# A change to a kernel

A Trainium2 kernel in raw Bass. Each change is traced through the code before it is run; then its result is given, and at the end why.

## The inputs

From the reference program:

~~~python
kernel_name = 'mk_dlrm_tower_d1_rec_r8_1a7abc'
~~~

The reference program's inputs, by name, type and shape:

~~~text
dense_ctx: float32 [512, 16]
ids: int32 [512, 39]
tbl_0: float32 [12500, 16]
tbl_1: float32 [12500, 16]
tbl_2: float32 [1250, 16]
tbl_3: float32 [1250, 16]
tbl_4: float32 [1000, 16]
tbl_5: float32 [1000, 16]
tbl_6: float32 [1250, 16]
tbl_7: float32 [125000, 16]
tbl_8: float32 [12500, 16]
tbl_9: float32 [1250, 16]
tbl_10: float32 [1250, 16]
tbl_11: float32 [1000, 16]
tbl_12: float32 [1250, 16]
tbl_13: float32 [1250, 16]
tbl_14: float32 [125000, 16]
tbl_15: float32 [1000, 16]
tbl_16: float32 [12500, 16]
tbl_17: float32 [1250, 16]
tbl_18: float32 [1250, 16]
tbl_19: float32 [125000, 16]
tbl_20: float32 [125000, 16]
tbl_21: float32 [1250, 16]
tbl_22: float32 [12500, 16]
tbl_23: float32 [12500, 16]
tbl_24: float32 [125000, 16]
tbl_25: float32 [12500, 16]
tbl_26: float32 [12500, 16]
tbl_27: float32 [12500, 16]
tbl_28: float32 [1250, 16]
tbl_29: float32 [125000, 16]
tbl_30: float32 [12500, 16]
tbl_31: float32 [125000, 16]
tbl_32: float32 [1000, 16]
tbl_33: float32 [1000, 16]
tbl_34: float32 [125000, 16]
tbl_35: float32 [1250, 16]
tbl_36: float32 [125000, 16]
tbl_37: float32 [125000, 16]
tbl_38: float32 [12500, 16]
W_top1: float32 [400, 512]
b_top1: float32 [512]
W_top2: float32 [512, 256]
b_top2: float32 [256]
W_top3: float32 [256, 1]
L0_rec_W0: float32 [128, 1521]
L0_rec_b0: float32 [128]
L0_rec_W1: float32 [128, 4992]
L0_rec_b1: float32 [128]
L0_rec_W2: float32 [128, 4992]
L0_rec_b2: float32 [128]
~~~

## The kernel

This version passes the check below.

~~~python
from contextlib import ExitStack
import numpy as np
import concourse.bass as bass
from concourse import mybir
F32 = mybir.dt.float32
F32R = mybir.dt.float32r
I32 = mybir.dt.int32
U32 = mybir.dt.uint32
ALU = mybir.AluOpType
ACT = mybir.ActivationFunctionType
AX = mybir.AxisListType
P = 128
B, F, D, H = 512, 39, 16, 128
FI, FO = 4, -(-F // 4)
FP = FI * FO
F1 = F + 1
CB = P // FI
COLS = CB * D
CHUNKS = B // CB
GB = P // D
GROUPS = CB // GB
R0 = F + 1
K0 = 3 * R0
T0 = (F // 2 + 1 + 2) // 3
COPIES = -(-(2 * R0 + F + 3 * T0) // F)
HID1, HID2, DENSE = 512, 256, 16
XT = 4
W1_PARTS = 3
C_FI, C_B, C_MASK = 0, FI, FI + CB
C_ID = C_MASK + GB
C_ALL = C_ID + P
JB = 4
OWNERS = "ADADAADADA"
BLOCKS = len(OWNERS)
HALF = BLOCKS // 2
NA, ND = OWNERS.count("A"), OWNERS.count("D")
NA0, ND0 = OWNERS[:HALF].count("A"), OWNERS[:HALF].count("D")
YA, YD = 4, 2
assert NA * GROUPS % YA == 0 and ND * GROUPS % YD == 0 and JB * BLOCKS >= F > JB * (BLOCKS - 1)
CHAINS = 2
STEPS = JB * ND
S_HALF = JB * NA0
S_CHAIN = F - STEPS
S_SUM = S_CHAIN + CHAINS
SLOTS = S_SUM + 1
L0_TILES, L0_PRODS = 4, 2
L0_AFTER = ((0, 3), (0, 8), (1, 3), (1, 8), (2, 3), (2, 8), (3, 1))
L0_AFTER_0 = ((1, 3), (1, 6), (1, 9), (2, 2), (2, 5), (2, 8), (3, 1))
LAY_AFTER, X0T_AFTER, G_AFTER = (0, 1), (1, 1), 6
DIAG_AFTER = {0: 0, 2: 1, 4: 2, 6: 3}
def lay_group(prev):
    return 0 if prev else 1
def fields_of(q):
    return range(JB * q, min(JB * q + JB, F))
def slot_of(q):
    return JB * OWNERS[:q].count("A")
def uses_before(i, ring, x):
    if i >= ring:
        return T0 * x + i - ring + 1
    return 0 if isinstance(x, int) and x == 0 else T0 * (x - 1) + range(i, T0, ring)[-1] + 1
def wait_done(engine, semaphore, count):
    if not (isinstance(count, int) and count <= 0):
        engine.wait_ge(semaphore, count)
def build(nc, a):
    ctx = ExitStack()
    with ctx:
        def sb(name, shape, dt=F32):
            return ctx.enter_context(nc.sbuf_tensor(name, shape, dt))
        def ps(name, shape=(P, 512), dt=F32):
            return ctx.enter_context(nc.psum_tensor(name, list(shape), dt))
        def sem(name):
            return ctx.enter_context(nc.semaphore(name))
        const = sb("const", [P, C_ALL])
        rows = sb("rows", [P, CHUNKS, FO], I32)
        first_row = sb("first_row", [P, FO], I32)
        emb = sb("emb", [P, 2, FO * D])
        wide = sb("wide", [P, D, FP])
        x0 = sb("x0", [FP, COLS])
        x0t = sb("x0t", [P, XT, GROUPS * F1])
        w0 = sb("w0", [K0, T0, H])
        w1h = sb("w1h", [P, F * H], F32R)
        w1l = sb("w1l", [P, F * H], F32R)
        w2 = sb("w2", [P, F, H])
        x0a = sb("x0a", [K0, COLS])
        tiles = sb("tiles", [K0, L0_TILES, COLS])
        prod0 = sb("prod0", [K0, L0_PRODS, COLS])
        x1 = sb("x1", [P, COLS])
        x1h = sb("x1h", [P, COLS], F32R)
        x1l = sb("x1l", [P, COLS], F32R)
        prods = sb("prods", [P, H, SLOTS])
        b1 = sb("b1", [P, H])
        chain = sb("chain", [P, CHAINS, H])
        x2t = sb("x2t", [P, GROUPS, H])
        diag = sb("diag", [P, 2, GB, F1])
        gram = sb("gram", [P, F1, B])
        z = sb("z", [P, 2, B])
        wt3 = sb("wt3", [P, HID2 // P])
        bias = sb("bias", [P, 2])
        bias2d = sb("bias2d", [P, 1])
        bt1 = sb("bt1", [P, HID1 // P])
        bt2 = sb("bt2", [P, HID2 // P])
        y = sb("y", [1, B])
        w0ab = gram[0:K0, 0:4, :].rearrange("p j b -> p (j b)")[:, 0:2 * T0 * H].rearrange("p (i n) -> p i n", i=2)
        after = prods[:, :, :].rearrange("p h s -> p (h s)")
        assert SLOTS * H >= 2 * HID1 + HID1 // P * HID2
        wt1 = after[:, 0:2 * HID1].rearrange("p (i n) -> p i n", i=2)
        wt2 = after[:, 2 * HID1:2 * HID1 + HID1 // P * HID2].rearrange("p (i n) -> p i n", i=HID1 // P)
        wt1_0, wt1d, dense = x1[:, :], x0a[0:DENSE, :], tiles[0:DENSE, 0, :]
        h1, h2 = gram[:, 0:4, :], gram[:, 4:6, :]
        scratch = nc.dram_tensor("x0_rows", (CHUNKS, COPIES * F, COLS), F32, kind="Internal").ap()
        acc0, misc = ps("acc0"), ps("misc")
        ya = [ps(f"ya{i}") for i in range(YA)]
        yd = [ps(f"yd{i}") for i in range(YD)]
        ids_in, const_in, w0_in, w1_in, w2_in = (sem(n) for n in ("ids_in", "const_in", "w0_in", "w1_in", "w2_in"))
        bias_in, mlp0_in, mlp_in, out_done = sem("bias_in"), sem("mlp0_in"), sem("mlp_in"), sem("out_done")
        gathered = [sem(f"gathered{i}") for i in range(2)]
        tile_in = [sem(f"tile_in{i}") for i in range(L0_TILES)]
        bias2d_ready = sem("bias2d_ready")
        w0_ready = sem("w0_ready")
        w1h_ready, w1_split = sem("w1h_ready"), sem("w1_split")
        rows_ready = sem("rows_ready")
        ones_ready = sem("ones_ready")
        wide_ready = sem("wide_ready")
        lay_done, x0_ready = sem("lay_done"), sem("x0_ready")
        scratch_in = sem("scratch_in")
        x0a_in = sem("x0a_in")
        prod0_ready, l0_done = sem("prod0_ready"), sem("l0_done")
        x1_ready = sem("x1_ready")
        x1h_front, x1h_back = sem("x1h_front"), sem("x1h_back")
        x1_front, x1_back = sem("x1_front"), sem("x1_back")
        z_sums = sem("z_sums")
        ya_ready, yd_ready = sem("ya_ready"), sem("yd_ready")
        ya_used, yd_used = sem("ya_used"), sem("yd_used")
        sums_done = sem("sums_done")
        x0t_done, x0t_ready = sem("x0t_done"), sem("x0t_ready")
        diag_ready = sem("diag_ready")
        g_done, g_ready = sem("g_done"), sem("g_ready")
        tail_mm, tail_act = sem("tail_mm"), sem("tail_act")
        FRONT, BACK = slice(0, (GROUPS - 1) * P), slice((GROUPS - 1) * P, COLS)
        def chunk_rows(c):
            return scratch[bass.ds(c, 1), :, :].rearrange("c r n -> (c r) n")
        def turned(c):
            return x0t[:, bass.ds(c & (XT - 1), 1), :].rearrange("p c n -> p (c n)")
        def w1_part(i):
            return slice(i * F // W1_PARTS * H, (i + 1) * F // W1_PARTS * H)
        def multiply0(engine, x, i):
            if i == 0:
                engine.wait_ge(x0a_in, 3 * 16 * (x + 1))
            slot = i % L0_TILES
            engine.wait_ge(tile_in[slot], 16 * (x * len(range(slot, T0, L0_TILES)) + i // L0_TILES + 1))
            wait_done(engine, l0_done, uses_before(i, L0_PRODS, x))
            engine.tensor_tensor(prod0[:, i % L0_PRODS, :], tiles[:, slot, :], x0a[:, :],
                                 ALU.mult).then_inc(prod0_ready, 1)
        hid, hid2 = (acc0, ya[0], ya[1], ya[2]), (yd[1], ya[3])
        block = ctx.enter_context(nc.Block())
        @block.sync
        def _(sp):
            def load_layer0(x):
                ready, free = 16 * (x + 1), T0 * x
                if not isinstance(x, int):
                    free = sp.to_reg(free)
                sp.wait_ge(scratch_in, ready)
                wait_done(sp, prod0_ready, free)
                for u in range(3):
                    sp.dma_start(x0a[u * R0:(u + 1) * R0, :], chunk_rows(x)[0:R0, :]).then_inc(x0a_in, 16)
                for i in range(T0):
                    wait_done(sp, prod0_ready, uses_before(i, L0_TILES, x))
                    sp.dma_start(tiles[:, i % L0_TILES, :],
                                 chunk_rows(x)[3 * i:3 * i + K0, :]).then_inc(tile_in[i % L0_TILES], 16)
            sp.dma_start(rows[:, :, :], a["ids"]).then_inc(ids_in, 16)
            sp.dma_start(first_row[:, :], a["first_row"]).then_inc(ids_in, 16)
            sp.dma_start(const[:, :], a["const"]).then_inc(const_in, 16)
            sp.dma_start(w0ab, a["w0ab"]).then_inc(w0_in, 16)
            for i, name in enumerate(("b0", "b2")):
                sp.dma_start(bias[:, i:i + 1], a[name].rearrange("(p o) -> p o", o=1)).then_inc(bias_in, 16)
            sp.dma_start(b1[:, :], a["b1"].rearrange("(o h) -> o h", o=1).to_broadcast([P, H])
                         ).then_inc(bias_in, 16)
            sp.dma_start(w2[:, :, :], a["w1"]).then_inc(w1_in, 16)
            load_layer0(0)
            load_layer0(1)
            sp.wait_ge(w1_split, W1_PARTS)
            sp.dma_start(w2[:, :, :], a["w2"]).then_inc(w2_in, 16)
            with sp.Fori(2, CHUNKS) as x:
                load_layer0(x)
            sp.dma_start(wt3[:, :], a["w_top3"]).then_inc(mlp_in, 16)
            sp.dma_start(bt1[:, :], a["b_top1"]).then_inc(mlp_in, 16)
            sp.dma_start(bt2[:, :], a["b_top2"]).then_inc(mlp_in, 16)
            sp.wait_ge(prod0_ready, T0 * CHUNKS)
            sp.dma_start(wt1d, a["W_top1"][3 * H:, :]).then_inc(mlp0_in, 16)
            sp.dma_start(dense, a["dense_t"]).then_inc(mlp0_in, 16)
            sp.wait_ge(x1_back, CHUNKS)
            sp.wait_ge(z_sums, CHUNKS)
            sp.dma_start(wt1_0, a["W_top1"][0:H, :]).then_inc(mlp0_in, 16)
            sp.wait_ge(sums_done, 2 * GROUPS * CHUNKS)
            sp.dma_start(wt1, a["W_top1"][H:3 * H, :].rearrange("(i p) n -> p i n", p=P)).then_inc(mlp_in, 16)
            sp.dma_start(wt2, a["W_top2"].rearrange("(i p) n -> p i n", p=P)).then_inc(mlp_in, 16)
            sp.wait_ge(tail_act, 8)
            sp.dma_start(a["out"].rearrange("b o -> o b"), y[:, :]).then_inc(out_done, 16)
            sp.wait_ge(out_done, 16)
        @block.gpsimd
        def _(pool):
            def gather(c, fo_range):
                wait_done(pool, wide_ready, c - 1)
                for fo in fo_range:
                    pool.indirect_dma_start(
                        emb[:, c % 2, fo * D:(fo + 1) * D], None, a["tables"],
                        bass.IndirectOffsetOnAxis(ap=rows[:, c, fo:fo + 1].bitcast(U32), axis=0),
                    ).then_inc(gathered[c % 2], 16)
            def widen(c):
                pool.wait_ge(gathered[c % 2], 16 * FO * (c // 2 + 1))
                if c:
                    pool.wait_ge(lay_done, c)
                e = emb[:, c % 2, :].rearrange("p (f d o) -> p d f o", d=D, o=1).to_broadcast([P, D, FO, FI])
                mask = const[:, C_FI:C_FI + FI].rearrange("p (d f o) -> p d f o", d=1, f=1)
                pool.tensor_tensor(wide[:, :, :].rearrange("p d (f o) -> p d f o", o=FI), e,
                                   mask.to_broadcast([P, D, FO, FI]), ALU.mult).then_inc(wide_ready, 1)
            def block_diagonal(c, g):
                n = GROUPS * c + g
                pool.wait_ge(x0t_ready, c + 1)
                wait_done(pool, g_done, n - 1)
                row = x0t[:, c % XT, g * F1:(g + 1) * F1].rearrange("p (o j) -> p o j", o=1)
                mask = const[:, C_MASK:C_MASK + GB].rearrange("p (b o) -> p b o", o=1)
                pool.tensor_tensor(diag[:, n % 2, :, :], row.to_broadcast([P, GB, F1]),
                                   mask.to_broadcast([P, GB, F1]), ALU.mult).then_inc(diag_ready, 1)
            pool.wait_ge(ids_in, 2 * 16)
            base = first_row[:, :].rearrange("p (o f) -> p o f", o=1).to_broadcast([P, CHUNKS, FO])
            pool.tensor_tensor(rows[:, :, :], rows[:, :, :], base, ALU.add).then_inc(rows_ready, 1)
            pool.wait_ge(rows_ready, 1)
            gather(0, range(FO))
            gather(1, range(1))
            pool.memset(x0t[:, :, :].rearrange("p c (g j) -> p (c g) j", j=F1)[:, :, F:F1], 1.0).then_inc(ones_ready, 1)
            pool.wait_ge(const_in, 16)
            pool.wait_ge(ones_ready, 1)
            widen(0)
            gather(1, range(1, FO))
            gather(2, range(2))
            widen(1)
            gather(2, range(2, FO))
            for c in range(CHUNKS):
                if c + 2 < CHUNKS:
                    widen(c + 2)
                for i in range(T0):
                    if c + 1 < CHUNKS:
                        multiply0(pool, c + 1, i)
                    if i in DIAG_AFTER:
                        block_diagonal(c, DIAG_AFTER[i])
                    if c + 3 < CHUNKS and 2 * i < FO:
                        gather(c + 3, range(2 * i, 2 * i + 2))
        @block.tensor
        def _(pe):
            def lay_out(c):
                pe.wait_ge(wide_ready, c + 1)
                for d in range(D):
                    mm = pe.matmul(misc[0:FP, d * CB:(d + 1) * CB], wide[:, d, :], const[:, C_B:C_B + CB],
                                   start=True, stop=True)
                mm.then_inc(lay_done, 1)
            def turn_x0(c):
                for g in range(GROUPS):
                    mm = pe.transpose(misc[:, g * F:(g + 1) * F], x0[0:F, g * P:(g + 1) * P],
                                      const[0:F, C_ID:C_ID + F])
                mm.then_inc(x0t_done, 1)
            def layer0(x, i):
                pe.wait_ge(prod0_ready, T0 * x + i + 1)
                if i == 0:
                    wait_done(pe, x1_ready, x)
                pe.matmul(acc0[:, :], w0[:, i, :], prod0[:, i % L0_PRODS, :],
                          start=(i == 0), stop=(i == T0 - 1)).then_inc(l0_done, 1)
            def gram_group(n, g):
                pe.wait_ge(sums_done, 2 * n + 2)
                pe.wait_ge(diag_ready, n + 1)
                wait_done(pe, g_ready, n)
                pe.matmul(misc[:, 0:GB * F1], x2t[:, g, :],
                          diag[:, g % 2, :, :].rearrange("p b j -> p (b j)"),
                          start=True, stop=True).then_inc(g_done, 1)
            def layer1_block(n, g, q):
                k = OWNERS[:q].count(OWNERS[q])
                if OWNERS[q] == "A":
                    out, ready = ya[(NA * g + k) % YA], ya_ready
                    wait_done(pe, ya_used, NA * n + k - YA + 1)
                else:
                    out, ready = yd[(ND * g + k) % YD], yd_ready
                    wait_done(pe, yd_used, JB * (ND * n + k - YD + 1))
                fields = fields_of(q)
                cols = slice(fields[0] * H, (fields[-1] + 1) * H)
                xs, out = slice(g * P, (g + 1) * P), out[:, 0:len(fields) * H]
                pe.matmul(out, x1h[:, xs], w1h[:, cols], start=True, stop=False)
                pe.matmul(out, x1h[:, xs], w1l[:, cols], start=False, stop=False)
                pe.matmul(out, x1l[:, xs], w1h[:, cols], start=False, stop=True).then_inc(ready, 1)
            def chunk(c, prev, nxt, lay):
                l0_after, late = L0_AFTER if prev else L0_AFTER_0, lay_group(prev)
                lay_after = LAY_AFTER[0] + late, LAY_AFTER[1]
                x0t_after = X0T_AFTER[0] + late, X0T_AFTER[1]
                for g in range(GROUPS):
                    if g == 0:
                        pe.wait_ge(x1_front, c + 1)
                    if g == GROUPS - 1:
                        pe.wait_ge(x1_back, c + 1)
                    for q in range(BLOCKS):
                        if lay and (g, q) == x0t_after:
                            pe.wait_ge(x0_ready, c + 3)
                            wait_done(pe, g_ready, GROUPS * c + late)
                        layer1_block(GROUPS * c + g, g, q)
                        if nxt and (g, q) in l0_after:
                            layer0(c + 1, l0_after.index((g, q)))
                        if lay and (g, q) == lay_after:
                            pe.wait_ge(x0t_ready, c + 2)
                            wait_done(pe, g_ready, GROUPS * c + late - 1)
                            lay_out(c + 2)
                        if lay and (g, q) == x0t_after:
                            turn_x0(c + 2)
                        if q == G_AFTER and (g or prev):
                            if lay and late <= g < late + 2:
                                pe.wait_ge((x0_ready, x0t_ready)[g - late], c + 3)
                            gram_group(GROUPS * c + g - 1, (g - 1) % GROUPS)
            pe.wait_ge(const_in, 16)
            lay_out(0)
            pe.wait_ge(x0_ready, 1)
            turn_x0(0)
            pe.wait_ge(w0_ready, 1)
            for i in range(T0):
                layer0(0, i)
            pe.wait_ge(x0t_ready, 1)
            lay_out(1)
            pe.wait_ge(x0_ready, 2)
            turn_x0(1)
            pe.wait_ge(w1_split, W1_PARTS)
            chunk(0, False, True, True)
            with pe.Fori(1, CHUNKS - 2) as c:
                chunk(c, True, True, True)
            chunk(CHUNKS - 2, True, True, False)
            chunk(CHUNKS - 1, True, False, False)
            def hidden1_early(m):
                cols = slice(m * P, (m + 1) * P)
                pe.matmul(hid[m][:, :], wt1_0[:, cols], z[:, 0, :], start=True, stop=False)
                pe.matmul(hid[m][:, :], wt1d[:, cols], dense, start=False, stop=False)
            pe.wait_ge(mlp0_in, 3 * 16)
            pe.wait_ge(z_sums, CHUNKS)
            hidden1_early(0)
            pe.wait_ge(ya_used, NA * GROUPS * CHUNKS - 2)
            hidden1_early(1)
            pe.wait_ge(ya_used, NA * GROUPS * CHUNKS)
            hidden1_early(2)
            hidden1_early(3)
            gram_group(GROUPS * CHUNKS - 1, GROUPS - 1)
            l2 = yd[0]
            pe.wait_ge(w2_in, 16)
            pe.wait_ge(g_ready, GROUPS * CHUNKS)
            for j in range(F):
                mm = pe.matmul(l2[:, :], w2[:, j, :], gram[:, j, :], start=(j == 0), stop=(j == F - 1))
            mm.then_inc(tail_mm, 1)
            pe.wait_ge(mlp_in, 5 * 16)
            for m, out in enumerate(hid):
                pe.matmul(out[:, :], wt1[:, 0, m * P:(m + 1) * P], gram[:, F, :], start=False, stop=False)
            pe.wait_ge(tail_act, 1)
            for m, out in enumerate(hid):
                pe.matmul(out[:, :], wt1[:, 1, m * P:(m + 1) * P], z[:, 1, :],
                          start=False, stop=True).then_inc(tail_mm, 1)
            for i in range(HID1 // P):
                pe.wait_ge(tail_act, 2 + i)
                for m, out in enumerate(hid2):
                    mm = pe.matmul(out[:, :], wt2[:, i, m * P:(m + 1) * P], h1[:, i, :],
                                   start=(i == 0), stop=(i == HID1 // P - 1))
                    if i == HID1 // P - 1:
                        mm.then_inc(tail_mm, 1)
            for i in range(HID2 // P):
                pe.wait_ge(tail_act, 6 + i)
                mm = pe.matmul(l2[0:1, :], wt3[:, i:i + 1], h2[:, i, :],
                               start=(i == 0), stop=(i == HID2 // P - 1))
            mm.then_inc(tail_mm, 1)
        @block.vector
        def _(dve):
            def multiply_add(c, g, q):
                n, k = GROUPS * c + g, OWNERS[:q].count("D")
                dve.wait_ge(yd_ready, ND * n + k + 1)
                for i, j in enumerate(fields_of(q)):
                    step = JB * k + i
                    wait_done(dve, yd_used, STEPS * n + step - CHAINS + 1)
                    product = yd[(ND * g + k) % YD][:, i * H:(i + 1) * H]
                    x = turned(c)[:, g * F1 + j:g * F1 + j + 1]
                    run = chain[:, step % CHAINS, :]
                    if step == STEPS - CHAINS:
                        wait_done(dve, sums_done, 2 * n)
                    out = run if step < STEPS - CHAINS else prods[:, :, S_CHAIN + step % CHAINS]
                    if step == 1:
                        dve.tensor_scalar(out, product, x, None, ALU.mult).then_inc(yd_used, 1)
                    else:
                        dve.scalar_tensor_tensor(out, product, x, run if step else b1[:, :],
                                                 ALU.mult, ALU.add).then_inc(yd_used, 1)
            def sum_half(c, g, half):
                n = GROUPS * c + g
                dve.wait_ge(ya_used, NA * n + (NA if half else NA0))
                if half:
                    dve.wait_ge(yd_used, STEPS * (n + 1))
                    dve.wait_ge(sums_done, 2 * n + 1)
                    wait_done(dve, g_done, n - GROUPS + 1)
                    src, out = prods[:, :, S_HALF:SLOTS], x2t[:, g, :]
                else:
                    wait_done(dve, sums_done, 2 * n)
                    src, out = prods[:, :, 0:S_HALF], prods[:, :, S_SUM]
                dve.tensor_reduce(out, src, AX.X, ALU.add).then_inc(sums_done, 1)
            def split_x1(c, cols, high, done):
                dve.wait_ge(high, c + 1)
                dve.tensor_tensor(x1l[:, cols], x1[:, cols], x1h[:, cols].bitcast(F32),
                                  ALU.subtract).then_inc(done, 1)
            def sum_dims(c):
                dve.tensor_reduce(z[:, 0, bass.ds(c * CB, CB)].rearrange("p (g b) -> p g b", g=GROUPS),
                                  x1[:, :].rearrange("p (g d b) -> p g b d", g=GROUPS, d=D), AX.X,
                                  ALU.add).then_inc(z_sums, 1)
            def chunk(c, prev, nxt):
                for g in range(GROUPS):
                    for half in range(2):
                        own = [q for q in range(half * HALF, (half + 1) * HALF) if OWNERS[q] == "D"]
                        for q in own:
                            multiply_add(c, g, q)
                            if q != own[0]:
                                continue
                            if nxt and (g, half) == (GROUPS - 1, 1):
                                split_x1(c + 1, FRONT, x1h_front, x1_front)
                            if (g, half) == (0, 0):
                                split_x1(c, BACK, x1h_back, x1_back)
                            if half:
                                sum_half(c, g, 0)
                            elif g:
                                sum_half(c, g - 1, 1)
                            elif prev:
                                sum_half(c - 1, GROUPS - 1, 1)
                            if (g, half) == (1, 0):
                                sum_dims(c)
            dve.wait_ge(w0_in, 16)
            dve.tensor_tensor(w0[:, :, :].rearrange("p s h -> p (s h)"), w0ab[:, 0], w0ab[:, 1],
                              ALU.add).then_inc(w0_ready, 1)
            w1 = w2[:, :, :].rearrange("p j h -> p (j h)")
            for i in range(W1_PARTS):
                dve.wait_ge(w1h_ready, i + 1)
                dve.tensor_tensor(w1l[:, w1_part(i)], w1[:, w1_part(i)], w1h[:, w1_part(i)].bitcast(F32),
                                  ALU.subtract).then_inc(w1_split, 1)
            for i in range(T0):
                multiply0(dve, 0, i)
            dve.wait_ge(bias_in, 3 * 16)
            split_x1(0, FRONT, x1h_front, x1_front)
            chunk(0, False, True)
            with dve.Fori(1, CHUNKS - 1) as c:
                chunk(c, True, True)
            chunk(CHUNKS - 1, True, False)
            sum_half(CHUNKS - 1, GROUPS - 1, 1)
        @block.scalar
        def _(act):
            def evacuate_layout(c):
                act.wait_ge(lay_done, c + 1)
                wait_done(act, x0t_done, c)
                wait_done(act, scratch_in, 16 * c)
                act.activation(x0[:, :].rearrange("p (g d b) -> p g d b", g=GROUPS, d=D),
                               misc[0:FP, :].rearrange("p (d g b) -> p g d b", d=D, b=GB),
                               ACT.Copy).then_inc(x0_ready, 1)
                act.wait_ge(x0_ready, c + 1)
                act.dma_start(chunk_rows(c).rearrange("(u j) n -> j u n", u=COPIES),
                              x0[0:F, :].rearrange("p (u n) -> p u n", u=1).to_broadcast([F, COPIES, COLS]),
                              ).then_inc(scratch_in, 16)
            def evacuate_x0t(c):
                act.wait_ge(x0t_done, c + 1)
                act.activation(turned(c).rearrange("p (g j) -> p g j", j=F1)[:, :, 0:F],
                               misc[:, 0:GROUPS * F].rearrange("p (g j) -> p g j", j=F),
                               ACT.Copy).then_inc(x0t_ready, 1)
            def evacuate_x1(c):
                act.wait_ge(l0_done, T0 * (c + 1))
                wait_done(act, z_sums, c)
                act.activation(x1[:, :], acc0[:, :], ACT.Identity, bias=bias[:, 0:1]).then_inc(x1_ready, 1)
                act.wait_ge(x1_ready, c + 1)
                act.activation(x1h[:, FRONT], x1[:, FRONT], ACT.Copy).then_inc(x1h_front, 1)
            def split_back(c):
                wait_done(act, ya_ready, NA * GROUPS * c)
                act.activation(x1h[:, BACK], x1[:, BACK], ACT.Copy).then_inc(x1h_back, 1)
            def evacuate_gram(n):
                act.wait_ge(g_done, n + 1)
                act.activation(gram[:, :, bass.ds(n * GB, GB)],
                               misc[:, 0:GB * F1].rearrange("p (b j) -> p j b", b=GB),
                               ACT.Copy).then_inc(g_ready, 1)
            def multiply(c, g, q):
                n, k = GROUPS * c + g, OWNERS[:q].count("A")
                act.wait_ge(ya_ready, NA * n + k + 1)
                if k in (0, NA0):
                    wait_done(act, sums_done, 2 * n + (1 if k else 0) - 1)
                for i, j in enumerate(fields_of(q)):
                    mm = act.activation(prods[:, :, slot_of(q) + i], ya[(NA * g + k) % YA][:, i * H:(i + 1) * H], ACT.Copy,
                                        scale=turned(c)[:, g * F1 + j:g * F1 + j + 1])
                mm.then_inc(ya_used, 1)
            def chunk(c, prev, nxt, lay):
                split_back(c)
                for g in range(GROUPS):
                    for q in range(BLOCKS):
                        if OWNERS[q] == "A":
                            multiply(c, g, q)
                        if lay and (g, q) == (LAY_AFTER[0] + lay_group(prev), LAY_AFTER[1] + 2):
                            evacuate_layout(c + 2)
                        if lay and (g, q) == (X0T_AFTER[0] + lay_group(prev), X0T_AFTER[1] + 2):
                            evacuate_x0t(c + 2)
                        if q == G_AFTER + 1 and (g or prev):
                            evacuate_gram(GROUPS * c + g - 1)
                        if nxt and (g, q) == (L0_AFTER[-1][0], L0_AFTER[-1][1] - 1):
                            evacuate_x1(c + 1)
            act.wait_ge(bias_in, 3 * 16)
            act.mul(bias2d[:, :], bias[:, 1:2], float(D)).then_inc(bias2d_ready, 1)
            evacuate_layout(0)
            evacuate_x0t(0)
            act.wait_ge(w1_in, 16)
            w1 = w2[:, :, :].rearrange("p j h -> p (j h)")
            for i in range(W1_PARTS):
                act.activation(w1h[:, w1_part(i)], w1[:, w1_part(i)], ACT.Copy).then_inc(w1h_ready, 1)
            evacuate_x1(0)
            evacuate_layout(1)
            evacuate_x0t(1)
            chunk(0, False, True, True)
            with act.Fori(1, CHUNKS - 2) as c:
                chunk(c, True, True, True)
            chunk(CHUNKS - 2, True, True, False)
            chunk(CHUNKS - 1, True, False, False)
            evacuate_gram(GROUPS * CHUNKS - 1)
            act.wait_ge(tail_mm, 1)
            act.wait_ge(bias2d_ready, 1)
            act.activation(z[:, 1, :], yd[0][:, :], ACT.Identity, bias=bias2d[:, 0:1]).then_inc(tail_act, 1)
            act.wait_ge(mlp_in, 5 * 16)
            for m, src in enumerate(hid):
                act.wait_ge(tail_mm, 2 + m)
                act.activation(h1[:, m, :], src[:, :], ACT.Relu, bias=bt1[:, m:m + 1]).then_inc(tail_act, 1)
            for m, src in enumerate(hid2):
                act.wait_ge(tail_mm, 6 + m)
                act.activation(h2[:, m, :], src[:, :], ACT.Relu, bias=bt2[:, m:m + 1]).then_inc(tail_act, 1)
            act.wait_ge(tail_mm, 8)
            act.activation(y[:, :], yd[0][0:1, :], ACT.Copy).then_inc(tail_act, 1)
def constants():
    pack = np.zeros((P, C_ALL), np.float32)
    for row in range(P):
        pack[row, C_FI + row // CB] = 1.0
        pack[row, C_B + row % CB] = 1.0
        pack[row, C_MASK + row % GB] = 1.0
        pack[row, C_ID + row] = 1.0
    return pack
def layer0_layout(w):
    w = w.reshape(H, F, F)
    pair = np.zeros((K0, 2, T0, H), np.float32)
    i = np.arange(F)
    for tile in range(T0):
        for u in range(3):
            shift = 3 * tile + u
            if shift > F // 2:
                continue
            pair[R0 * u:R0 * u + F, 0, tile] = w[:, i, (i + shift) % F].T
            if shift:
                pair[R0 * u:R0 * u + F, 1, tile] = w[:, (i + shift) % F, i].T
    return pair.reshape(K0, 2, T0 * H)
def kernel(**inputs):
    import concourse.bacc as bacc
    from concourse.bass_utils import run_bass_kernel_spmd
    def host(name):
        return np.ascontiguousarray(np.asarray(inputs[name]))
    tables = [host(f"tbl_{f}") for f in range(F)]
    starts = np.cumsum([0] + [len(t) for t in tables])
    field = np.minimum(np.arange(FP), F - 1).reshape(FO, FI)
    arrays = {
        "tables": np.concatenate(tables),
        "ids": host("ids").reshape(CHUNKS, CB, F)[:, :, field].transpose(3, 1, 0, 2).reshape(P, CHUNKS, FO),
        "first_row": np.repeat(starts[field.T].astype(np.int32), CB, axis=0),
        "const": constants(),
        "w0ab": layer0_layout(host("L0_rec_W0")),
        "w1": host("L0_rec_W1").reshape(H, F, H).transpose(2, 1, 0),
        "w2": host("L0_rec_W2").reshape(H, F, H).transpose(2, 1, 0),
        "b0": host("L0_rec_b0"), "b1": host("L0_rec_b1"), "b2": host("L0_rec_b2"),
        "W_top1": host("W_top1"), "W_top2": host("W_top2"),
        "dense_t": host("dense_ctx").T,
        "w_top3": host("W_top3").reshape(HID2 // P, P).T,
        "b_top1": host("b_top1").reshape(HID1 // P, P).T,
        "b_top2": host("b_top2").reshape(HID2 // P, P).T,
    }
    nc = bacc.Bacc("TRN2", target_bir_lowering=False, num_devices=1)
    aps = {}
    for name in arrays:
        arrays[name] = np.ascontiguousarray(arrays[name])
        aps[name] = nc.dram_tensor(f"in_{name}", arrays[name].shape, mybir.dt.from_np(arrays[name].dtype),
                                   kind="ExternalInput").ap()
    aps["out"] = nc.dram_tensor("out_y", (B, 1), F32, kind="ExternalOutput").ap()
    build(nc, aps)
    r = run_bass_kernel_spmd(nc, [{f"in_{n}": v for n, v in arrays.items()}], core_ids=[0])
    return r.results[0]["out_y"]
~~~

## The check

Each version is built for the chip and then run in the instruction-level simulator with its race detector on. The run must end, and the outputs must be finite and agree with the reference within bounds. A version can fail by a data race, a semaphore race, a deadlock, NaN or inf, wrong values, a read of memory that it has not written, or a refusal by the build. The simulator fills memory that was never written with NaN and refuses most reads of bytes that still belong to an earlier tile. The race detector takes semaphore waits and drains, with what follows from them, as order. Queue order serves between TensorE's matmuls and transposes, except in the row-tile case below; on another engine it does not order a compute instruction's write after an earlier compute instruction's read, whatever the distance. It also counts as data races, when nothing orders them, two engines on one PSUM bank and 32-partition quadrant, reads included; two matmuls from different row tiles of one tiling mode into one bank and quadrant; and two Pool instructions in which different Q7 cores both read or both write the same 16 partitions, the cores being counted from each operand's start partition. A wait on an engine's compute instruction covers its earlier compute instructions. Most reads of SBUF or PSUM bytes last written under another tensor's name are refused, padding included.

## Change 1, to the kernel above

~~~diff
--- before.py
+++ after.py
@@ -1,4 +1,5 @@
 from contextlib import ExitStack
+from itertools import islice
 import numpy as np
 import concourse.bass as bass
 from concourse import mybir
@@ -25,6 +26,12 @@
 COPIES = -(-(2 * R0 + F + 3 * T0) // F)
 HID1, HID2, DENSE = 512, 256, 16
 XT = 4
+OLD = 4
+SET = P // CB
+SETS = CHUNKS // SET - 1
+STEPS_X0 = 4
+DS = D // STEPS_X0
+assert OLD == SET
 W1_PARTS = 3
 C_FI, C_B, C_MASK = 0, FI, FI + CB
 C_ID = C_MASK + GB
@@ -46,10 +53,37 @@
 L0_TILES, L0_PRODS = 4, 2
 L0_AFTER = ((0, 3), (0, 8), (1, 3), (1, 8), (2, 3), (2, 8), (3, 1))
 L0_AFTER_0 = ((1, 3), (1, 6), (1, 9), (2, 2), (2, 5), (2, 8), (3, 1))
-LAY_AFTER, X0T_AFTER, G_AFTER = (0, 1), (1, 1), 6
+G_AFTER = 6
+LATE_L0 = (0, SET - 1)
+X0_AT = {(0, 1, 1): 2, (1, 0, 1): 3, (2, 2, 8): 4, (2, 3, 1): 5, (2, 3, 8): 6, (3, 0, 1): 7}
+TURN_AT = {(0, 2, 1): 2, (1, 1, 1): 3, (3, 1, 1): 4, (3, 3, 1): 5}
+ROWS_AT = {(3, 0, 4): 4, (3, 2, 6): 5}
+for c_ in range(SET, CHUNKS - 2):
+    TURN_AT[c_, 3, 1] = c_ + 2
+    ROWS_AT[c_, 2, 6] = c_ + 2
+for m_ in range(2, SETS + 1):
+    for s_, (g_, q_) in enumerate(((0, 1), (0, 8), (1, 1), (1, 8))):
+        X0_AT[SET * m_ - 2, g_, q_] = OLD + STEPS_X0 * (m_ - 1) + s_
+EVACUATED = 2
+SET_AT = {(0, 5): (1, 4), (0, 6): (1, 4)}
+for i_ in range(T0):
+    SET_AT[1, i_] = 1, 3 - i_ % 2
+    SET_AT[2, i_] = 1, 3
+    if i_:
+        SET_AT[3, i_] = 2, 2
+    SET_AT[4, i_] = SET_AT[5, i_] = 2, 2
+    if i_ > 3:
+        SET_AT[6, i_] = 3, 2
+    SET_AT[7, i_] = SET_AT[8, i_] = SET_AT[9, i_] = 3, 2
 DIAG_AFTER = {0: 0, 2: 1, 4: 2, 6: 3}
-def lay_group(prev):
-    return 0 if prev else 1
+def done_by(table, first, at):
+    return first + sum(key < at for key in table)
+def behind(table, at):
+    c, g, q = at
+    q -= EVACUATED
+    if q < 0:
+        c, g, q = (c, g - 1, q + BLOCKS) if g else (c - 1, GROUPS - 1, q + BLOCKS)
+    return table.get((c, g, q))
 def fields_of(q):
     return range(JB * q, min(JB * q + JB, F))
 def slot_of(q):
@@ -71,11 +105,12 @@
         def sem(name):
             return ctx.enter_context(nc.semaphore(name))
         const = sb("const", [P, C_ALL])
-        rows = sb("rows", [P, CHUNKS, FO], I32)
-        first_row = sb("first_row", [P, FO], I32)
+        rows = sb("rows", [P, OLD * FO + SETS * F], I32)
+        first_row = sb("first_row", [P, OLD * FO + SETS * F], I32)
         emb = sb("emb", [P, 2, FO * D])
+        embs = sb("embs", [P, F * D])
         wide = sb("wide", [P, D, FP])
-        x0 = sb("x0", [FP, COLS])
+        x0 = sb("x0", [FP, SET, COLS])
         x0t = sb("x0t", [P, XT, GROUPS * F1])
         w0 = sb("w0", [K0, T0, H])
         w1h = sb("w1h", [P, F * H], F32R)
@@ -113,6 +148,7 @@
         yd = [ps(f"yd{i}") for i in range(YD)]
         ids_in, const_in, w0_in, w1_in, w2_in = (sem(n) for n in ("ids_in", "const_in", "w0_in", "w1_in", "w2_in"))
         bias_in, mlp0_in, mlp_in, out_done = sem("bias_in"), sem("mlp0_in"), sem("mlp_in"), sem("out_done")
+        set_in = sem("set_in")
         gathered = [sem(f"gathered{i}") for i in range(2)]
         tile_in = [sem(f"tile_in{i}") for i in range(L0_TILES)]
         bias2d_ready = sem("bias2d_ready")
@@ -139,6 +175,8 @@
         FRONT, BACK = slice(0, (GROUPS - 1) * P), slice((GROUPS - 1) * P, COLS)
         def chunk_rows(c):
             return scratch[bass.ds(c, 1), :, :].rearrange("c r n -> (c r) n")
+        def x0_of(c):
+            return x0[:, c % SET, :]
         def turned(c):
             return x0t[:, bass.ds(c & (XT - 1), 1), :].rearrange("p c n -> p (c n)")
         def w1_part(i):
@@ -167,7 +205,7 @@
                     wait_done(sp, prod0_ready, uses_before(i, L0_TILES, x))
                     sp.dma_start(tiles[:, i % L0_TILES, :],
                                  chunk_rows(x)[3 * i:3 * i + K0, :]).then_inc(tile_in[i % L0_TILES], 16)
-            sp.dma_start(rows[:, :, :], a["ids"]).then_inc(ids_in, 16)
+            sp.dma_start(rows[:, :], a["ids"]).then_inc(ids_in, 16)
             sp.dma_start(first_row[:, :], a["first_row"]).then_inc(ids_in, 16)
             sp.dma_start(const[:, :], a["const"]).then_inc(const_in, 16)
             sp.dma_start(w0ab, a["w0ab"]).then_inc(w0_in, 16)
@@ -202,10 +240,20 @@
             def gather(c, fo_range):
                 wait_done(pool, wide_ready, c - 1)
                 for fo in fo_range:
+                    i = c * FO + fo
                     pool.indirect_dma_start(
                         emb[:, c % 2, fo * D:(fo + 1) * D], None, a["tables"],
-                        bass.IndirectOffsetOnAxis(ap=rows[:, c, fo:fo + 1].bitcast(U32), axis=0),
+                        bass.IndirectOffsetOnAxis(ap=rows[:, i:i + 1].bitcast(U32), axis=0),
                     ).then_inc(gathered[c % 2], 16)
+            def gather_set(m, f_range):
+                if m > 1:
+                    pool.wait_ge(lay_done, OLD + STEPS_X0 * (m - 1))
+                for f in f_range:
+                    i = OLD * FO + (m - 1) * F + f
+                    pool.indirect_dma_start(
+                        embs[:, f * D:(f + 1) * D], None, a["tables"],
+                        bass.IndirectOffsetOnAxis(ap=rows[:, i:i + 1].bitcast(U32), axis=0),
+                    ).then_inc(set_in, 16)
             def widen(c):
                 pool.wait_ge(gathered[c % 2], 16 * FO * (c // 2 + 1))
                 if c:
@@ -223,8 +271,7 @@
                 pool.tensor_tensor(diag[:, n % 2, :, :], row.to_broadcast([P, GB, F1]),
                                    mask.to_broadcast([P, GB, F1]), ALU.mult).then_inc(diag_ready, 1)
             pool.wait_ge(ids_in, 2 * 16)
-            base = first_row[:, :].rearrange("p (o f) -> p o f", o=1).to_broadcast([P, CHUNKS, FO])
-            pool.tensor_tensor(rows[:, :, :], rows[:, :, :], base, ALU.add).then_inc(rows_ready, 1)
+            pool.tensor_tensor(rows[:, :], rows[:, :], first_row[:, :], ALU.add).then_inc(rows_ready, 1)
             pool.wait_ge(rows_ready, 1)
             gather(0, range(FO))
             gather(1, range(1))
@@ -236,16 +283,20 @@
             gather(2, range(2))
             widen(1)
             gather(2, range(2, FO))
+            left = {m: iter(range(F)) for m in range(1, SETS + 1)}
             for c in range(CHUNKS):
-                if c + 2 < CHUNKS:
+                if c + 2 < OLD:
                     widen(c + 2)
                 for i in range(T0):
                     if c + 1 < CHUNKS:
                         multiply0(pool, c + 1, i)
                     if i in DIAG_AFTER:
                         block_diagonal(c, DIAG_AFTER[i])
-                    if c + 3 < CHUNKS and 2 * i < FO:
-                        gather(c + 3, range(2 * i, 2 * i + 2))
+                    if c == 0 and 2 * i < FO:
+                        gather(3, range(2 * i, 2 * i + 2))
+                    elif (c, i) in SET_AT:
+                        m, n = SET_AT[c, i]
+                        gather_set(m, islice(left[m], n))
         @block.tensor
         def _(pe):
             def lay_out(c):
@@ -254,11 +305,21 @@
                     mm = pe.matmul(misc[0:FP, d * CB:(d + 1) * CB], wide[:, d, :], const[:, C_B:C_B + CB],
                                    start=True, stop=True)
                 mm.then_inc(lay_done, 1)
+            def turn_set(m, s):
+                pe.wait_ge(set_in, 16 * F * m)
+                by_dim = embs[:, :].rearrange("p (f d) -> p d f", d=D)
+                for i in range(DS):
+                    mm = pe.transpose(misc[0:F, i * P:(i + 1) * P], by_dim[:, DS * s + i, :], const[:, C_ID:C_ID + P])
+                mm.then_inc(lay_done, 1)
             def turn_x0(c):
                 for g in range(GROUPS):
-                    mm = pe.transpose(misc[:, g * F:(g + 1) * F], x0[0:F, g * P:(g + 1) * P],
+                    mm = pe.transpose(misc[:, g * F:(g + 1) * F], x0_of(c)[0:F, g * P:(g + 1) * P],
                                       const[0:F, C_ID:C_ID + F])
                 mm.then_inc(x0t_done, 1)
+            def misc_free(at):
+                pe.wait_ge(x0_ready, done_by(X0_AT, 2, at))
+                pe.wait_ge(x0t_ready, done_by(TURN_AT, 2, at))
+                wait_done(pe, g_ready, GROUPS * at[0] + at[1] - (1 if at[2] <= G_AFTER else 0))
             def layer0(x, i):
                 pe.wait_ge(prod0_ready, T0 * x + i + 1)
                 if i == 0:
@@ -268,7 +329,6 @@
             def gram_group(n, g):
                 pe.wait_ge(sums_done, 2 * n + 2)
                 pe.wait_ge(diag_ready, n + 1)
-                wait_done(pe, g_ready, n)
                 pe.matmul(misc[:, 0:GB * F1], x2t[:, g, :],
                           diag[:, g % 2, :, :].rearrange("p b j -> p (b j)"),
                           start=True, stop=True).then_inc(g_done, 1)
@@ -286,31 +346,29 @@
                 pe.matmul(out, x1h[:, xs], w1h[:, cols], start=True, stop=False)
                 pe.matmul(out, x1h[:, xs], w1l[:, cols], start=False, stop=False)
                 pe.matmul(out, x1l[:, xs], w1h[:, cols], start=False, stop=True).then_inc(ready, 1)
-            def chunk(c, prev, nxt, lay):
-                l0_after, late = L0_AFTER if prev else L0_AFTER_0, lay_group(prev)
-                lay_after = LAY_AFTER[0] + late, LAY_AFTER[1]
-                x0t_after = X0T_AFTER[0] + late, X0T_AFTER[1]
+            def chunk(c):
+                l0_after = L0_AFTER_0 if c in LATE_L0 else L0_AFTER
                 for g in range(GROUPS):
                     if g == 0:
                         pe.wait_ge(x1_front, c + 1)
                     if g == GROUPS - 1:
                         pe.wait_ge(x1_back, c + 1)
                     for q in range(BLOCKS):
-                        if lay and (g, q) == x0t_after:
-                            pe.wait_ge(x0_ready, c + 3)
-                            wait_done(pe, g_ready, GROUPS * c + late)
+                        at = c, g, q
                         layer1_block(GROUPS * c + g, g, q)
-                        if nxt and (g, q) in l0_after:
+                        if c + 1 < CHUNKS and (g, q) in l0_after:
                             layer0(c + 1, l0_after.index((g, q)))
-                        if lay and (g, q) == lay_after:
-                            pe.wait_ge(x0t_ready, c + 2)
-                            wait_done(pe, g_ready, GROUPS * c + late - 1)
-                            lay_out(c + 2)
-                        if lay and (g, q) == x0t_after:
-                            turn_x0(c + 2)
-                        if q == G_AFTER and (g or prev):
-                            if lay and late <= g < late + 2:
-                                pe.wait_ge((x0_ready, x0t_ready)[g - late], c + 3)
+                        if at in X0_AT:
+                            misc_free(at)
+                            if X0_AT[at] < OLD:
+                                lay_out(X0_AT[at])
+                            else:
+                                turn_set((X0_AT[at] - OLD) // STEPS_X0 + 1, (X0_AT[at] - OLD) % STEPS_X0)
+                        if at in TURN_AT:
+                            misc_free(at)
+                            turn_x0(TURN_AT[at])
+                        if q == G_AFTER and (g or c):
+                            misc_free(at)
                             gram_group(GROUPS * c + g - 1, (g - 1) % GROUPS)
             pe.wait_ge(const_in, 16)
             lay_out(0)
@@ -324,11 +382,8 @@
             pe.wait_ge(x0_ready, 2)
             turn_x0(1)
             pe.wait_ge(w1_split, W1_PARTS)
-            chunk(0, False, True, True)
-            with pe.Fori(1, CHUNKS - 2) as c:
-                chunk(c, True, True, True)
-            chunk(CHUNKS - 2, True, True, False)
-            chunk(CHUNKS - 1, True, False, False)
+            for c in range(CHUNKS):
+                chunk(c)
             def hidden1_early(m):
                 cols = slice(m * P, (m + 1) * P)
                 pe.matmul(hid[m][:, :], wt1_0[:, cols], z[:, 0, :], start=True, stop=False)
@@ -341,6 +396,7 @@
             pe.wait_ge(ya_used, NA * GROUPS * CHUNKS)
             hidden1_early(2)
             hidden1_early(3)
+            pe.wait_ge(g_ready, GROUPS * CHUNKS - 1)
             gram_group(GROUPS * CHUNKS - 1, GROUPS - 1)
             l2 = yd[0]
             pe.wait_ge(w2_in, 16)
@@ -445,17 +501,25 @@
             sum_half(CHUNKS - 1, GROUPS - 1, 1)
         @block.scalar
         def _(act):
+            def write_rows(c):
+                act.wait_ge(x0_ready, c + 1 if c < OLD else OLD + STEPS_X0 * (c // SET))
+                wait_done(act, scratch_in, 16 * c)
+                act.dma_start(chunk_rows(c).rearrange("(u j) n -> j u n", u=COPIES),
+                              x0_of(c)[0:F, :].rearrange("p (u n) -> p u n", u=1).to_broadcast([F, COPIES, COLS]),
+                              ).then_inc(scratch_in, 16)
             def evacuate_layout(c):
                 act.wait_ge(lay_done, c + 1)
-                wait_done(act, x0t_done, c)
-                wait_done(act, scratch_in, 16 * c)
-                act.activation(x0[:, :].rearrange("p (g d b) -> p g d b", g=GROUPS, d=D),
+                act.activation(x0_of(c).rearrange("p (g d b) -> p g d b", g=GROUPS, d=D),
                                misc[0:FP, :].rearrange("p (d g b) -> p g d b", d=D, b=GB),
                                ACT.Copy).then_inc(x0_ready, 1)
-                act.wait_ge(x0_ready, c + 1)
-                act.dma_start(chunk_rows(c).rearrange("(u j) n -> j u n", u=COPIES),
-                              x0[0:F, :].rearrange("p (u n) -> p u n", u=1).to_broadcast([F, COPIES, COLS]),
-                              ).then_inc(scratch_in, 16)
+                write_rows(c)
+            def evacuate_set(m, s):
+                act.wait_ge(lay_done, OLD + STEPS_X0 * (m - 1) + s + 1)
+                act.wait_ge(x0t_done, SET * m)
+                act.wait_ge(scratch_in, 16 * SET * m)
+                act.activation(x0[0:F, :, :].rearrange("p c (g d b) -> p d (c g) b", g=GROUPS, d=D)[:, DS * s:DS * (s + 1)],
+                               misc[0:F, :].rearrange("p (d n b) -> p d n b", d=DS, b=GB),
+                               ACT.Copy).then_inc(x0_ready, 1)
             def evacuate_x0t(c):
                 act.wait_ge(x0t_done, c + 1)
                 act.activation(turned(c).rearrange("p (g j) -> p g j", j=F1)[:, :, 0:F],
@@ -484,19 +548,25 @@
                     mm = act.activation(prods[:, :, slot_of(q) + i], ya[(NA * g + k) % YA][:, i * H:(i + 1) * H], ACT.Copy,
                                         scale=turned(c)[:, g * F1 + j:g * F1 + j + 1])
                 mm.then_inc(ya_used, 1)
-            def chunk(c, prev, nxt, lay):
+            def chunk(c):
                 split_back(c)
                 for g in range(GROUPS):
                     for q in range(BLOCKS):
+                        at = c, g, q
                         if OWNERS[q] == "A":
                             multiply(c, g, q)
-                        if lay and (g, q) == (LAY_AFTER[0] + lay_group(prev), LAY_AFTER[1] + 2):
-                            evacuate_layout(c + 2)
-                        if lay and (g, q) == (X0T_AFTER[0] + lay_group(prev), X0T_AFTER[1] + 2):
-                            evacuate_x0t(c + 2)
-                        if q == G_AFTER + 1 and (g or prev):
+                        step, turn = behind(X0_AT, at), behind(TURN_AT, at)
+                        if step is not None and step < OLD:
+                            evacuate_layout(step)
+                        elif step is not None:
+                            evacuate_set((step - OLD) // STEPS_X0 + 1, (step - OLD) % STEPS_X0)
+                        if turn is not None:
+                            evacuate_x0t(turn)
+                        if at in ROWS_AT:
+                            write_rows(ROWS_AT[at])
+                        if q == G_AFTER + 1 and (g or c):
                             evacuate_gram(GROUPS * c + g - 1)
-                        if nxt and (g, q) == (L0_AFTER[-1][0], L0_AFTER[-1][1] - 1):
+                        if c + 1 < CHUNKS and (g, q) == (L0_AFTER[-1][0], L0_AFTER[-1][1] - 1):
                             evacuate_x1(c + 1)
             act.wait_ge(bias_in, 3 * 16)
             act.mul(bias2d[:, :], bias[:, 1:2], float(D)).then_inc(bias2d_ready, 1)
@@ -509,11 +579,8 @@
             evacuate_x1(0)
             evacuate_layout(1)
             evacuate_x0t(1)
-            chunk(0, False, True, True)
-            with act.Fori(1, CHUNKS - 2) as c:
-                chunk(c, True, True, True)
-            chunk(CHUNKS - 2, True, True, False)
-            chunk(CHUNKS - 1, True, False, False)
+            for c in range(CHUNKS):
+                chunk(c)
             evacuate_gram(GROUPS * CHUNKS - 1)
             act.wait_ge(tail_mm, 1)
             act.wait_ge(bias2d_ready, 1)
@@ -556,10 +623,15 @@
     tables = [host(f"tbl_{f}") for f in range(F)]
     starts = np.cumsum([0] + [len(t) for t in tables])
     field = np.minimum(np.arange(FP), F - 1).reshape(FO, FI)
+    ids, first = host("ids"), starts[:F].astype(np.int32)
+    old = ids[:OLD * CB].reshape(OLD, CB, F)[:, :, field].transpose(3, 1, 0, 2).reshape(P, OLD * FO)
+    sets = ids[OLD * CB:].reshape(SETS, P, F).transpose(1, 0, 2).reshape(P, SETS * F)
+    first_old = np.tile(np.repeat(first[field.T], CB, axis=0), (1, OLD))
+    first_sets = np.tile(first, (P, SETS))
     arrays = {
         "tables": np.concatenate(tables),
-        "ids": host("ids").reshape(CHUNKS, CB, F)[:, :, field].transpose(3, 1, 0, 2).reshape(P, CHUNKS, FO),
-        "first_row": np.repeat(starts[field.T].astype(np.int32), CB, axis=0),
+        "ids": np.concatenate([old, sets], axis=1),
+        "first_row": np.concatenate([first_old, first_sets], axis=1),
         "const": constants(),
         "w0ab": layer0_layout(host("L0_rec_W0")),
         "w1": host("L0_rec_W1").reshape(H, F, H).transpose(2, 1, 0),
~~~

### Trace

1. The diff in order.
 - Constants and tables: OLD=SET=4, SETS=3, STEPS_X0=DS=4, plus X0_AT, TURN_AT, ROWS_AT, SET_AT, `done_by` and `behind`.
 - Buffers: `rows` and `first_row` become [128,157], `embs` [128,624] is new, `x0` gains four slots.
 - Semaphore `set_in` and helper `x0_of` are new.
 - Pool: flat row index, `gather_set`, no widen beyond chunk 3.
 - PE: `turn_set`, `misc_free`, no g_ready wait in `gram_group`, unrolled chunks, a wait before the final gram.
 - ACT: `write_rows` split out, `evacuate_set`, table-driven evacuations.
 - Host: ids and offsets are packed to match.

2. Space. Could the 9 KiB of growth overflow SBUF? In bytes per partition:
 - const 688, rows and first_row 1256, emb 1280, embs 2496, wide 2560, x0 8192, x0t 2560, w0 3584: 22616.
 - w1h, w1l and w2 59904: 82520.
 - x0a 2048, tiles 8192, prod0 6144, the three x1 buffers 6144: 105048.
 - prods (26 slots) 13312, b1 512, chain 1024, x2t 2048, diag 2560: 124504.
 - gram 81920, z 4096, y 2048, small ones 44: 212612.

 The Trainium skill's SBUF page gives 224 KiB active less 16 KiB of descriptor scratch, about 208 KiB. Rounding each tensor to 32 bytes gives 212768; to 64, 212928. It fits, by only a few hundred bytes or less. Any further builder reservation is not printed, so this remains the thinnest margin.

3. Index packing. `old` is (FI,CB,OLD,FO) flattened, so column c*10+fo on partition fi*32+b matches `i = c * FO + fo`. `first_old` tiles the same [128,10] four times. Set columns start at 40 + (m-1)*39, and partition p is example 128m+p. The last column is 40+117-1=156, inside 157. The in-place Pool add has int32 inputs and output, and `rows_ready` precedes all gathers.

4. `embs`. Does every read follow its write? SET_AT for m=1 has capacity 4+4+18+21=47, so 39 gathers end at (2,4). Set 2 has 12+14+14=40, ending at (5,6). Set 3 has 6+14+14+14=48, ending at (9,2). PE waits `set_in` 624, 1248 and 1872. Could set 2 increments satisfy the set 1 wait? Set 2 issues only after `lay_done` 8, and that eighth increment follows the wait of 624; set 3 likewise needs 12. This also closes overwriting `embs` while PE reads it.

5. `turn_set` operands. Input is [128,39] with step 16, identity [128,128], output `misc[0:F, i*128:(i+1)*128]`: fp32, four outputs filling 512 columns of one bank. ACT reads `(d n b)`, with p = n*8+b and n = 4*chunk+group. The destination merges c (stride 512, count 4) and g (stride 128, count 4) into 16 steps of 128, then d stride 8. The merge is regular, and three free dimensions is what the old evacuation used. Step s fills d 4s to 4s+3. The layout matches g,d,b order, which closes the value question.

6. `x0` slots. Set 1 reuses slots 0 to 3: `evacuate_set` waits x0t_done 4 and scratch_in 64. Turn 3 is at (1,1,1), and its row DMA is issued at ACT (1,0,3), both before (2,3,0). Set 2 needs turns and rows through 7, placed at (5,3,1) and (5,2,6), before chunk 6. Set 3 needs 11, at (9,3,1) and (9,2,6). Row DMA 4 waits x0_ready 8, row 8 waits 12, row 12 waits 16; steps 4 to 7 give exactly 5 to 8. The set 3 tail `behind` maps (10,2,0) back to (10,1,8), before rows at (10,2,6). Every overwrite is gated.

7. `misc` as one PSUM bank. At (3,1,1): x0_ready = 2+6=8, x0t_ready = 2+2=4, g_ready = 12+1-1=12, and grams 0 to 11 have been issued. At (2,2,8), q exceeds 6, so g_ready is 10, including the gram at (2,2,6). At a gram the count is 4c+g-1 = n, equal to the removed wait. Tables end at 2+14=16 for both counters. The start keeps x0_ready 1, x0t_ready 1 and x0_ready 2 explicitly; before the last gram g_ready 63 stands. PE writes and ACT reads are therefore separated.

8. Could PE wait for an evacuation that ACT reaches only after a later PE block? Evacuations trail by two blocks. An event at q=1 is drained at q=3, before the gram at 6; a gram at q=7, before q=8; q=8 at q=0 of the next group, before q=1. At (2,3,0) ACT does `evacuate_set`, then waits on x1; PE issues the last layer0 at (2,3,1) ahead of its `misc_free`. That possible cycle opens.

9. Pool cycles. At c=6, i=4 `gather_set(3)` waits `lay_done` 12, from PE (6,1,8). By then PE needs only layer0(7,0..3) and diag through n=24, all issued earlier by Pool. At c=3, i=1 the wait for 8 comes from PE (3,0,1), and that point needs only older products. Set 1's gathers end after `multiply0(3,4)`, needing l0_done 23 from (2,0,8), and block diagonal 2, needing gram 8 at (2,1,6); both precede (2,2,8). Set 2's end needs gram 21 at (5,2,6), before (6,0,1). No cycle appears.

10. Layer 0 timing. Row 4 is sent at ACT (3,0,4), and late order starts layer0(4,0) at (3,1,3). Row 5 at (3,2,6) precedes chunk 4. Later rows lead by two chunks. Old widen waits `lay_done` c, valid since c stops at 3; `widen(3)` at c=1 needs lay_out(2) at (0,1,1).

11. `x0t` ring. Turn c+2 replaces chunk c-2. Turn 5 at (3,3,1) overwrites chunk 1; PE has passed gram 13, hence sums_done 28, and its ya_used and diag_ready waits. Thus DVE, ACT and Pool readers are finished through semaphores. New readers: chunk c+2's blocks follow the gram at (c,3,6), which waits x0t_ready c+3; chunk 1 is covered by the wait of 2 at (0,1,1).

12. Weighing. The riskiest new access is the reuse of `x0`, closed by `act.wait_ge(scratch_in, 16 * SET * m)` with x0t_done; the shared `misc` is closed by `misc_free`. The remaining doubt is the few hundred bytes of SBUF left. The forecast is a pass, with a build refusal for space as the likeliest alternative.

Verdict before the run: it passes the check (chance of passing: 77 in 100).

### Result

The version passed the check. It also gave the right result on a Trainium2 chip.

## Why change 1 passed

A near version failed with a semaphore race:

~~~text
SemaphoreRace: Activation (I-6105) increments semaphore 125:scratch_in from 32 to 48 and is not ordered after SP (I-75)'s wait for it >= 32, which can be met by Activation (I-6058) (incremented it to 32) and also by this update: on hardware the wait may pass after either.
~~~

From that version to this one:

~~~diff
--- before.py
+++ after.py
@@ -504,4 +504,5 @@
             def write_rows(c):
                 act.wait_ge(x0_ready, c + 1 if c < OLD else OLD + STEPS_X0 * (c // SET))
+                wait_done(act, scratch_in, 16 * c)
                 act.dma_start(chunk_rows(c).rearrange("(u j) n -> j u n", u=COPIES),
                               x0_of(c)[0:F, :].rearrange("p (u n) -> p u n", u=1).to_broadcast([F, COPIES, COLS]),
~~~

The easy thing to lose is the one-in-flight rule on `scratch_in`. Before the change, `evacuate_layout` held `wait_done(act, scratch_in, 16 * c)`, which guarded the single `x0` buffer and also kept row DMAs apart. Four `x0` slots remove the first need for chunks 0 to 3, but not the second, because every row DMA still adds 16 to the same semaphore.

SP waits `scratch_in` >= `16 * (x + 1)`. In the near version `write_rows` had no wait on `scratch_in`, so the DMA taking the count from 32 to 48 (likely chunk 2's) could run beside the one ending at 32 (likely chunk 1's). SP's wait for 32 in `load_layer0(1)` could then be met by either, as the message says.

The added line makes ACT see `16 * c` before it issues row c, so chunk 2's increments start only after chunk 1's 16 have arrived. The rule comes from the message. The Trainium skill's DMA page supports it: engines finish separately, so two DMAs in flight on one semaphore can fill each other's count. On the chip the near version could load unfinished rows; not run.

`misc` is kept safe by `misc_free`, and `x0` reuse by the x0t_done and scratch_in waits in `evacuate_set`.

The trace in hindsight. Steps 6 and 7 carry most of the pass; step 4's shared-count question was never asked of `scratch_in`, so `write_rows`' wait on it went unexamined.

Step 2, "prod0 6144": `L0_PRODS` is 2, so 4096. The total is 210564, leaving about 2,300 bytes before rounding; "a few hundred bytes or less" is false there, and again in step 12. The two rounded totals are 2048 too high as well.

Step 9, "l0_done 23 from (2,0,8)": `multiply0(3,4)` waits for 21+4-2+1 = 24, from layer0(3,2) at (2,1,3). That still precedes (2,2,8).

Step 10, "Later rows lead by two chunks": row 6 goes out at (4,2,6) and layer0(6,0) runs at (5,0,3), under one chunk later.

Step 11, "the gram at (c,3,6), which waits x0t_ready c+3": this fails for chunk 4. Turn 4 is at (3,1,1), so the gram at (2,3,6) waits only for 4; the gram at (3,1,6) waits for 5, still before chunk 4's blocks.

The pass settles the space doubt.

To carry over. When a change gives a buffer more slots and moves its reuse wait, check whether that wait also kept DMAs sharing one completion semaphore from being in flight together while another engine waits on intermediate counts.
